# A change to a kernel

A Trainium2 kernel in raw Bass. Each change is traced through the code before it is run; then its result is given, and at the end why.

## The inputs

From the reference program:

~~~python
kernel_name = 'mk_adaln_ffn_d1_seqx_r2_412dc3'
~~~

The reference program's inputs, by name, type and shape:

~~~text
x: float32 [32, 128, 512]
itok_B_0_63: int32 [32]
L0_cond_W: float32 [64, 512, 512]
L0_cond_b: float32 [64, 512]
L0_ffn_w_gate: float32 [1536, 512]
L0_ffn_w_up: float32 [1536, 512]
L0_ffn_w_down: float32 [512, 1536]
~~~

## The kernel

This version passes the check below. Parts that the changes do not touch are left out, as marked.

~~~python
from contextlib import ExitStack
import concourse.bass as bass
from concourse import mybir
B, S, H = 32, 128, 512
CATS = 64
INNER = 1536
BLOCK = 32
P = 128
CHUNK = 512
CHUNKS = B * S // CHUNK
BPC = CHUNK // S
KH = H // P
NT = INNER // P
ROW = NT * CHUNK
PIECE_TILES = 3
PIECE = PIECE_TILES * CHUNK
Q = NT // PIECE_TILES
PIECES = Q * CHUNKS
WCOLS = INNER * H // P
WBLOCKS = WCOLS // BLOCK
TILE_BLOCKS = 512 // BLOCK
SLICES = 3
WSLICES = WCOLS // 512
BANKS = 6
PASS1 = (6, 5, 6, 5, 6, 6, 0, 0)
LEAD = 8
RING = 4
SPILLED = 19
KEPT = PIECES - SPILLED
AHEAD = 6
# ... lines 31 to 36 stand in the diff
ROUND = 1.5 * 2.0 ** 23
ROUND32 = ROUND * 32
RMAX = bass.bass_isa.ReduceOp.max
def adaln_ffn(nc, x, cats, cond_w, cond_b, w_gate, w_up, w_down, out):
    f32, f16, i16 = mybir.dt.float32, mybir.dt.float16, mybir.dt.int16
    i32, u16, bf16 = mybir.dt.int32, mybir.dt.uint16, mybir.dt.bfloat16
    ALU, ACT, AX = mybir.AluOpType, mybir.ActivationFunctionType, mybir.AxisListType
# ... lines 44 to 47 left out
    with ctx:
        arena = ctx.enter_context(nc.sbuf_tensor("arena", [P, 207 * 1024], mybir.dt.uint8))
        base = nc.sbuf_base - 207 * 1024
        def place(name, offset, shape, dt):
            return nc.alloc_sbuf_tensor_at(name, [P] + shape, dt, offset=base + offset)
        K = 1024
        wt_gate = place("wt_gate", 0, [2, KH, INNER], f16)
# ... lines 55 to 65 stand in the diff
        act_codes = place("act_codes", 0, [PIECES, PIECE], i16)
        wt_up = place("wt_up", 96 * K, [2, KH, INNER], f16)
        wt_down = place("wt_down", 120 * K, [2, NT, H], f16)
        w_ring = place("w_ring", 96 * K, [BPC, KH, H], f32)
        x_ring = place("x_ring", 128 * K, [BPC, H], f32)
# ... lines 71 to 84 stand in the diff
        o_even = place("o_even", 96 * K, [Q, 2, PIECE_TILES, CHUNK], f16)
        o_odd_head = place("o_odd_head", R + 44 * K, [Q // 2, 2, PIECE_TILES, CHUNK], f16)
        o_odd_tail = place("o_odd_tail", 0, [Q // 2, 2, PIECE_TILES, CHUNK], f16)
        gate_odd = place("gate_odd", R, [PIECE], f32)
        ocode = place("ocode", R + 6 * K, [2, PIECE], i16)
# ... lines 90 to 93 left out
        C = R + 56 * K
        wstep = place("wstep", C, [3, WBLOCKS], f32)
        wrecip = place("wrecip", C + 2304, [3, WBLOCKS], f32)
        ident32 = place("ident32", C + 4608, [P], f32)
        ident16 = place("ident16", C + 5120, [P], f16)
# ... lines 99 to 107 stand in the diff
        NS = 48
        scal = place("scal", C + 6816, [NS], f32)
        cat_id = place("cat_id", C + 7008, [B], i32)
        assert C + 7136 <= 207 * K
        def cond_chunk_at(i):
            last = isinstance(i, int) and i == CHUNKS - 1
# ... lines 114 to 120 stand in the diff
            return (j + LEAD) % PIECES
        def product_at(j):
            if j >= PIECES - RING:
# ... lines 124 to 151 left out
        psum = [ctx.enter_context(nc.psum_tensor(f"bank{n}", [P, CHUNK], f32)) for n in range(6)]
        wt_bank = ctx.enter_context(nc.psum_tensor("wt_bank", [P, 2, KH, P], f16))
        bias_bank = ctx.enter_context(nc.psum_tensor("bias_bank", [P, 512], f32))
        def down_bank(h, r):
            if h == 0:
                return psum[r][:, :]
            if r < 2:
                return psum[BPC + r][:, :]
# ... lines 160 to 182 stand in the diff
        gate_in = [sem(f"gate_in{n}") for n in range(RING)]
        code_made, sig_made, sigq_made = sem("code_made"), sem("sig_made"), sem("sigq_made")
        neg_made, mag_vector, mag_scalar = sem("neg_made"), sem("mag_vector"), sem("mag_scalar")
        product_made = sem("product_made")
        product_out = [sem(f"product_out{n}") for n in range(RING)]
        back_in = [sem(f"back_in{n}") for n in range(AHEAD)]
        act_made = sem("act_made")
        up_in = [sem(f"up_in{n}") for n in range(AHEAD)]
        umag_made, max_used = sem("umag_made"), sem("max_used")
        up_again_in = [sem(f"up_again_in{n}") for n in range(2)]
        gate_again_in = [sem(f"gate_again_in{n}") for n in range(2)]
        sgn_made, signed_made = sem("sgn_made"), sem("signed_made")
        ucode_made, prod_used = sem("ucode_made"), sem("prod_used")
        ocode_made, ohigh_made, o_ready = sem("ocode_made"), sem("ohigh_made"), sem("o_ready")
        xres_in = [sem(f"xres_in{n}") for n in range(2)]
        y_out_done = [sem(f"y_out_done{n}") for n in range(2)]
        ky_made = sem("ky_made")
        out_done, y_made, piece_used = sem("out_done"), sem("y_made"), sem("piece_used")
        third_coded, third_high, third_ready = sem("third_coded"), sem("third_high"), sem("third_ready")
        part_max, all_max = sem("part_max"), sem("all_max")
        scalar_step, scale_ready = sem("scalar_step"), sem("scale_ready")
# ... lines 204 to 206 left out
        w_mul = [scalar_column() for _ in range(3)]
        w_div = [scalar_column() for _ in range(3)]
        s_x, k_x = scalar_column(), scalar_column()
# ... lines 210 to 227 left out
        def _(sp):
            def load_x_batch(i, r, first):
# ... lines 230 to 234 left out
                sp.dma_start(x_ring[:, r, :],
                             x_flat[bass.ds(b, 1), :, :].rearrange("a s d -> (a s) d")).then_inc(x_in[r], 16)
            def load_w_batch(i, r, first):
# ... lines 238 to 240 left out
                if not first:
                    sp.wait_ge(cond_done, b - BPC + 1)
# ... lines 243 to 252 left out
            def load_chunk(i, gate_part):
                for r in range(BPC):
                    load_x_batch(i, r, False)
                    load_w_batch(i, r, False)
                    if gate_part is not None and r % 2 == 1:
                        at = SLICES * (gate_part + r // 2)
                        sp.dma_start(wf[:, at:at + SLICES, :], wg_view[:, at:at + SLICES, :]).then_inc(wgate_in, 16)
            load_chunk(1, 0)
# ... lines 261 to 274 stand in the diff
                n = gate_piece(j)
                sp.wait_ge(stage_out[n % Q % 2], stored(n, 0))
                sp.dma_start(gate_ring[:, j % RING, :], piece_rows(gate_dram, n)).then_inc(gate_in[j % RING], 16)
# ... lines 278 to 284 stand in the diff
                sp.wait_ge(code_made, j + 1)
                load_gate(j + RING)
                if 1 <= j <= SPILLED:
# ... lines 288 to 326 left out
            def finish_chunk(i, pairs_left, last):
                for r in range(BPC):
                    if r < pairs_left:
                        used = held(sp, Q * i + 2 * Q + r + 2)
                        sp.wait_ge(idx_in, 16)
                        sp.wait_ge(ucode_made, used)
                        sp.wait_ge(sgn_made, used)
# ... lines 334 to 341 left out
            with sp.Fori(0, CHUNKS - 3) as i:
                finish_chunk(i, BPC, False)
            finish_chunk(CHUNKS - 3, 1, False)
            finish_chunk(CHUNKS - 2, 0, False)
            finish_chunk(CHUNKS - 1, 0, True)
            for r in range(2):
# ... lines 348 to 360 stand in the diff
            for which in range(PROD + 1):
                over_partitions(which)
        @block.scalar
        def _(act):
            act.dma_start(cat_row[0:CATS, :], cats.rearrange("(a n) -> a n", a=1).to_broadcast([CATS, B]))\
                .then_inc(bias_in, 16)
            act.dma_start(bias_rows[0:CATS, :], cond_b).then_inc(bias_in, 16)
            def copy_xt(i, r, first):
                b = BPC * i + r
                act.wait_ge(x_turned, b + 1)
                if not first or r >= 2:
# ... lines 372 to 410 stand in the diff
                if n % PIECE_TILES == 0 and (not first or q >= 2):
                    act.wait_ge(stage_out[q % 2], done)
                    act.wait_ge(piece_maxed, Q * i + q - 1)
                act.wait_ge(tile_done, t + 1)
                nc.scalar.activation(stage[:, q % 2, n % PIECE_TILES, :], psum[n % BANKS][:, :], ACT.Copy)\
                    .then_inc(tile_copied, 1)
                if n % PIECE_TILES == PIECE_TILES - 1:
                    act.wait_ge(tile_copied, t + 1)
                    act.dma_start(piece_rows(dram, Q * i + q - side * PIECES),
# ... lines 420 to 437 stand in the diff
            for i in range(1, 4):
                gate_chunk(i, False, 1, False)
            gate_chunk(4, False, 2, True)
# ... lines 441 to 456 left out
            def code_magnitude(j):
# ... lines 458 to 460 left out
                nc.scalar.activation(cmag[:, j % 2, :], code[:, j % 2, :], ACT.Abs).then_inc(mag_scalar, 1)
            j = 0
            for c in range(CHUNKS):
                for n in range(NT):
                    copy_tile(CHUNKS + c, n, False, up_dram, 1)
# ... lines 466 to 472 stand in the diff
                        sigmoid(j)
                        if mag_by_act(j):
                            code_magnitude(j)
                        j += 1
            assert j == PIECES
            def up_magnitude(k):
                if k < 2:
                    src = stage[:, k, :, :].rearrange("p t c -> p (t c)")
                else:
                    act.wait_ge(up_in[up_slot(k - 2)], 16 * ((k - 2) // AHEAD) + 16)
                    src = up_ring[:, up_slot(k - 2), :]
                if k >= MSLOTS:
                    act.wait_ge(max_used, k - MSLOTS + 1)
                nc.scalar.activation(umag[:, k % MSLOTS, :], src, ACT.Abs, scale=k_u).then_inc(umag_made, 1)
# ... lines 487 to 489 left out
            def up_codes(i, first):
                for q in range(Q):
# ... lines 492 to 499 left out
                    nc.scalar.activation(ocode[:, q % 2, :], up_again(q), ACT.Copy, scale=k_u)\
                        .then_inc(ucode_made, 1)
            act.wait_ge(umag_made, PIECES)
            up_codes(0, True)
            with act.Fori(1, CHUNKS) as i:
# ... lines 505 to 511 stand in the diff
                if not first or r >= 2:
                    pe.wait_ge(x_copied, b - 1)
                for k in range(KH):
# ... lines 515 to 538 stand in the diff
                mm = nc.tensor.matmul(bias_bank[:, m * B:(m + 1) * B], bias_rows[0:CATS, m * P:(m + 1) * P],
                                      onehot[0:CATS, :], start=True, stop=True)
            mm.then_inc(bias_summed, 1)
            cond_chunk(0, True, False)
            with pe.Fori(1, CHUNKS - 1) as i:
                cond_chunk(i, False, False)
            cond_chunk(CHUNKS - 1, False, True)
            def tile_matmul(i, c, n, wt, first):
# ... lines 547 to 549 left out
                bank = psum[n % BANKS]
                for k in range(KH):
# ... lines 552 to 556 left out
                    nc.tensor.matmul(bank[:, :], w_hi, x_lo, start=False, stop=False)
                    mm = nc.tensor.matmul(bank[:, :], w_lo, x_hi, start=False, stop=(k == KH - 1))
                mm.then_inc(tile_done, 1)
            def gate_chunk(i):
                first = isinstance(i, int) and i == 0
# ... lines 562 to 576 stand in the diff
            for n in range(NT):
                tile_matmul(2 * CHUNKS - 1, CHUNKS - 1, n, wt_up, False)
            def down_tile(h, q, r, t):
                k, bank = PIECE_TILES * q + t, down_bank(h, r)
                o_hi, o_lo = (o_slot(h, q)[:, part, t, r * P:(r + 1) * P] for part in range(2))
# ... lines 582 to 584 left out
            def first_piece():
                for t in range(PIECE_TILES):
# ... lines 587 to 590 left out
                    for r in range(BPC):
                        mm = down_tile(0, 0, r, t)
                mm.then_inc(piece_used, 1)
            def down_quarter(i, h, q, first):
                pe.wait_ge(o_ready, Q * i + q + 1)
                for r in range(BPC):
                    if q == 0 and not first:
                        pe.wait_ge(y_made, BPC * (i - 2) + r + 1)
                    for t in range(PIECE_TILES):
                        mm = down_tile(h, q, r, t)
                    if q == Q - 1:
                        mm.then_inc(out_done, 1)
# ... lines 603 to 609 stand in the diff
                    if h == 0 and q == 0:
                        first_piece()
                    else:
# ... lines 613 to 618 left out
        def _(dve):
            steps = [0]
            def link(ins):
                steps[0] += 1
# ... lines 623 to 630 stand in the diff
                            ALU.is_equal).then_inc(onehot_made, 1)
            def weight_steps(w, which):
                link(V.tensor_scalar(wstep[:, w, :], wstep[:, w, :], 1.0 / W_QMAX, TINY, ALU.mult, ALU.max))
                link(V.reciprocal(wrecip[:, w, :], wstep[:, w, :]))
                V.tensor_reduce(pm[which], wstep[:, w, :], AX.X, ALU.max).then_inc(part_max, 1)
            def weight_scale(w, which):
# ... lines 637 to 640 left out
                link(V.tensor_scalar(tmp[2].bitcast(i32), e_i, -1.0, 268.0, ALU.mult, ALU.add))
                link(V.tensor_scalar(mul_i, tmp[2].bitcast(i32), 23, None, ALU.logical_shift_left))
                link(V.tensor_scalar(tmp[2].bitcast(i32), e_i, 14.0, None, ALU.subtract))
                steps[0] += 1
# ... lines 645 to 667 stand in the diff
                V.tensor_tensor(cond_chunk_at(i)[:, :, :, r * S:(r + 1) * S].rearrange("p a k s -> p (a k) s"),
# ... lines 669 to 680 stand in the diff
                dve.wait_ge(cond_copied, BPC * i + BPC)
                V.tensor_reduce(cond_max[:, bass.ds(i, 1)],
                                cond_chunk_at(i).rearrange("p a k s -> p (a k s)"),
# ... lines 684 to 690 stand in the diff
                V.tensor_reduce(wstep[:, 0, m * part:(m + 1) * part],
                                wf[:, SLICES * m:SLICES * (m + 1), :].rearrange("p n (g e) -> p (n g) e", e=BLOCK),
                                AX.X, ALU.max, apply_absolute_value=True).then_inc(wblocks_maxed, 1)
            def after_chunk_3(r):
                if r == 0:
                    gate_blocks(3)
                if r == 1:
                    dve.wait_ge(wblocks_maxed, KH)
# ... lines 699 to 733 stand in the diff
                dve.wait_ge(xq_ready, count)
            def x_codes(i):
                whole = cond_chunk_at(i).rearrange("p a k s -> p (a k s)")
                V.tensor_scalar(xcode[:, :], whole, k_x, None, ALU.mult).then_inc(xcode_made, 1)
                dve.wait_ge(xcode_made, i + 1)
                split_codes(i)
            def piece_max(i, q, side):
                dve.wait_ge(tile_copied, NT * (CHUNKS * side + i) + PIECE_TILES * (q + 1))
                V.tensor_reduce(tile_max[:, side, bass.ds(Q * i + q, 1)], stage[:, q % 2, :, :].rearrange("p t c -> p (t c)"),
                                AX.X, ALU.max, apply_absolute_value=True).then_inc(piece_maxed, 1)
# ... lines 744 to 750 left out
            def down_blocks(i):
                dve.wait_ge(wdown_tile_in, 16 * i + 16)
                V.tensor_reduce(wstep[:, 2, bass.ds(i * (WBLOCKS // KH), WBLOCKS // KH)],
                                wd_tile[:, :].rearrange("p (g e) -> p g e", e=BLOCK),
                                AX.X, ALU.max, apply_absolute_value=True).then_inc(wdown_maxed, 1)
            def gate_chunk(i, w):
                it = i if w == 1 else i - 4
                last = isinstance(i, int) and i == CHUNKS - 1
                if not last:
# ... lines 760 to 767 stand in the diff
                        piece_max(i, q, 0)
                if w == 1:
                    down_blocks(i)
            def late_chunk(i, w, which):
                piece_max(i, 0, 0)
                weight_steps(w, which)
# ... lines 774 to 794 stand in the diff
            dve.wait_ge(wup_in, 16)
            link(V.tensor_reduce(wstep[:, 1, :], wf[:, :, :].rearrange("p n (g e) -> p (n g) e", e=BLOCK),
                                 AX.X, ALU.max, apply_absolute_value=True))
# ... lines 798 to 809 left out
            def step_from_max(which, values, unit, step, factor, meanwhile=None):
                V.tensor_reduce(pm[which], values, AX.X, ALU.max).then_inc(part_max, 1)
# ... lines 812 to 817 left out
                V.tensor_scalar(factor, tmp[1], unit, None, ALU.mult).then_inc(scale_ready, 1)
# ... lines 819 to 824 left out
            V.tensor_copy(tmp[1], s_x).then_inc(scale_ready, 1)
            step_from_max(GATE, tile_max[:, 0, :], tmp[2], s_g, k_g)
            def code_magnitude(j):
# ... lines 828 to 830 left out
                V.tensor_scalar(cmag[:, j % 2, :], code[:, j % 2, :], -1.0, None, ALU.mult).then_inc(neg_made, 1)
                dve.wait_ge(neg_made, mags_to(j))
                V.tensor_tensor(cmag[:, j % 2, :], code[:, j % 2, :], cmag[:, j % 2, :], ALU.max).then_inc(mag_vector, 1)
            def max_step(j):
# ... lines 835 to 845 left out
                if SPILLED + RING <= j < PIECES - RING:
                    at = j - SPILLED - RING
                    dve.wait_ge(tile_done, NT * (CHUNKS + -(-(6 * at + 6) // 8)))
                V.tensor_tensor_reduce(product_at(j), cmag[:, j % 2, :], sigq[:, :], 1.0, 0.0, ALU.mult, ALU.max,
                                       p_max[:, j:j + 1]).then_inc(product_made, 1)
            def act_step(m):
                n = gate_piece((SPILLED + m) % PIECES)
                used = -(-(3 * (n + 1) - 24) // 8)
                if used > 0 and 3 * n < 80:
                    dve.wait_ge(tile_done, NT * (CHUNKS + min(used, CHUNKS - 1)))
                if m >= RING:
                    dve.wait_ge(act_made, m - 2)
                if m < KEPT:
                    src = product_at(SPILLED + m)
                else:
                    k = m - KEPT
                    dve.wait_ge(back_in[back_slot(k)], 16 * (k // AHEAD) + 16)
                    src = back_ring[:, back_slot(k), :]
                V.tensor_scalar(act_piece(n), src, k_p, None, ALU.mult).then_inc(act_made, 1)
# ... lines 865 to 894 left out
            def product_max(k):
# ... lines 896 to 898 left out
                V.tensor_tensor_reduce(junk[:, k % 2, :], act_piece(max_piece(k)), umag[:, k % MSLOTS, :], 1.0, 0.0,
                                       ALU.mult, ALU.max, o_max[:, k:k + 1]).then_inc(max_used, 1)
# ... lines 901 to 904 left out
            def signed_up(i, q):
                dve.wait_ge(ucode_made, Q * i + q + 1)
                dve.wait_ge(sgn_made, Q * i + q + 1)
                V.tensor_tensor(ocode[:, q % 2, :], ocode[:, q % 2, :], sgn[:, q % 2, :], ALU.mult).then_inc(signed_made, 1)
            step_from_max(PROD, o_max[:, :], c_o, s_o, k_o, lambda: signed_up(0, 0))
            dve.wait_ge(scale_ready, R_PROD)
            def first_codes():
                dve.wait_ge(signed_made, 1)
                for t in range(PIECE_TILES):
                    cols, last = slice(t * CHUNK, (t + 1) * CHUNK), t == PIECE_TILES - 1
                    high, low = (o_slot(0, 0)[:, part, t, :] for part in range(2))
                    V.scalar_tensor_tensor(out=ocode[:, 0, cols], in0=act_codes[:, 0, cols], scalar=k_o,
                                           in1=ocode[:, 0, cols], op0=ALU.mult, op1=ALU.mult)\
                        .then_inc(prod_used if last else third_coded, 1)
                    dve.wait_ge(prod_used if last else third_coded, 1 if last else t + 1)
                    V.tensor_scalar(high, ocode[:, 0, cols], ROUND32, ROUND32, ALU.add, ALU.subtract)\
                        .then_inc(ohigh_made if last else third_high, 1)
                    dve.wait_ge(ohigh_made if last else third_high, 1 if last else t + 1)
                    V.tensor_tensor(low, ocode[:, 0, cols], high, ALU.subtract)\
                        .then_inc(o_ready if last else third_ready, 1)
                signed_up(0, 1)
                V.tensor_scalar(k_y, s_o, w_div[2], None, ALU.mult).then_inc(ky_made, 1)
            def product_codes(i, q, h, first, last=False):
                n = Q * i + q
                high, low = (o_slot(h, q)[:, part, :, :].rearrange("p t c -> p (t c)") for part in range(2))
# ... lines 930 to 990 left out
~~~

## The check

Each version is built for the chip and then run in the instruction-level simulator with its race detector on. The run must end, and the outputs must be finite and agree with the reference within bounds. A version can fail by a data race, a semaphore race, a deadlock, NaN or inf, wrong values, a read of memory that it has not written, or a refusal by the build. The simulator fills memory that was never written with NaN and refuses most reads of bytes that still belong to an earlier tile.

## Change 1, to the kernel above

~~~diff
--- before.py
+++ after.py
@@ -31,6 +31,7 @@
 PASS2 = {5: (0, 0, 3, 4), 6: (4, 4, 4, 4), 7: (4, 4, 1, 0)}
 MSLOTS = 4
 ACT_MAG = 3
+TURNED = 7
 ACT_QMAX = 32767.0
 W_QMAX = 7.0
 TINY = 1e-12
@@ -55,11 +56,13 @@
         prod_ring = place("prod_ring", 0, [RING, PIECE], f32)
         prod_kept = place("prod_kept", 24 * K, [KEPT - 2 * RING, PIECE], f32)
         cond_head = place("cond_head", 24 * K, [CHUNKS - 1, KH, CHUNK], f32)
-        xq_head = place("xq_head", 24 * K, [CHUNKS - 1, 2, KH, CHUNK], f16)
+        xq_head = place("xq_head", 24 * K, [CHUNKS - 1, KH, 2, CHUNK], f16)
         bias_rows = place("bias_rows", 80 * K, [H], f32)
         onehot = place("onehot", 82 * K, [B], f32)
         xcode = place("xcode", 84 * K, [KH * CHUNK], i16)
         wd_tile = place("wd_tile", 88 * K, [INNER], f32)
+        ramp = place("ramp", 94 * K, [32], f32)
+        ramp_turned = place("ramp_turned", 94 * K + 128, [32], f32)
         code = place("code", 80 * K, [2, PIECE], i16)
         sigq = place("sigq", 86 * K, [PIECE], u16)
         cmag = place("cmag", 89 * K, [2, PIECE], i16)
@@ -71,14 +74,13 @@
         xt = place("xt", 136 * K, [2, KH, S], f32)
         R = 144 * K
         wf = place("wf", R, [WSLICES, 512], f32)
-        ws = place("ws", R + 24 * K, [SLICES, 512], f32)
-        wparts = place("wparts", R + 30 * K, [SLICES, 2, 512], f16)
+        wparts = place("wparts", R + 24 * K, [WSLICES, 2, 512], f16)
         stage = place("stage", R + 36 * K, [2, PIECE_TILES, CHUNK], f32)
         gate_ring = place("gate_ring", R, [RING, PIECE], f32)
         sig = place("sig", R + 24 * K, [2, PIECE], f32)
         back_ring = place("back_ring", R, [AHEAD, PIECE], f32)
         cond_last = place("cond_last", R + 48 * K, [1, KH, CHUNK], f32)
-        xq_last = place("xq_last", R + 48 * K, [1, 2, KH, CHUNK], f16)
+        xq_last = place("xq_last", R + 48 * K, [1, KH, 2, CHUNK], f16)
         up_ring = place("up_ring", R, [AHEAD, PIECE], f32)
         umag = place("umag", 96 * K, [MSLOTS, PIECE], i16)
         junk = place("junk", 108 * K, [2, PIECE], bf16)
@@ -99,9 +101,8 @@
         bias = place("bias", C + 5376, [B, KH], f32)
         cat_f = place("cat_f", C + 5888, [B], f32)
         cat_row = place("cat_row", C + 6016, [B], i32)
-        part_i = place("part_i", C + 6144, [1], i32)
         part_f = place("part_f", C + 6176, [1], f32)
-        cond_max = place("cond_max", C + 6208, [CHUNKS + 1], f32)
+        cond_max = place("cond_max", C + 6208, [CHUNKS + 2], f32)
         tile_max = place("tile_max", C + 6272, [2, PIECES + 1], f32)
         p_max = place("p_max", C + 6560, [PIECES], f32)
         o_max = place("o_max", C + 6688, [PIECES], f32)
@@ -114,7 +115,7 @@
             return cond_last[:, 0:1, :, :] if last else cond_head[:, bass.ds(i, 1), :, :]
         def xq_at(i, part):
             last = isinstance(i, int) and i == CHUNKS - 1
-            return xq_last[:, 0:1, part, :, :] if last else xq_head[:, bass.ds(i, 1), part, :, :]
+            return xq_last[:, 0:1, :, part, :] if last else xq_head[:, bass.ds(i, 1), :, part, :]
         def act_piece(n):
             return act_codes[:, bass.ds(n, 1), :].rearrange("p a n -> p (a n)")
         def gate_piece(j):
@@ -160,23 +161,32 @@
             if r == 2:
                 return wt_bank[:, :, :, :].rearrange("p h k n -> p (h k n)").bitcast(f32)
             return bias_bank[:, :]
+        TURN_BANKS = (wt_bank, bias_bank, psum[5], psum[4], psum[3], psum[2])
+        def turn_bank(n):
+            bank = TURN_BANKS[n if n < len(TURN_BANKS) else n % 2]
+            if bank is wt_bank:
+                return wt_bank[:, :, :, :]
+            return bank[:, :].bitcast(f16).rearrange("p (h k n) -> p h k n", h=2, k=KH)
         def sem(name):
             return ctx.enter_context(nc.semaphore(name))
         idx_in, bias_in, wgate_in, wup_in = sem("idx_in"), sem("bias_in"), sem("wgate_in"), sem("wup_in")
         w_in = [sem(f"w_in{n}") for n in range(BPC)]
         x_in = [sem(f"x_in{n}") for n in range(BPC)]
-        consts, idents = sem("consts"), sem("idents")
+        ident_made, kx_made = sem("ident_made"), sem("kx_made")
         onehot_made, bias_summed, bias_ready = sem("onehot_made"), sem("bias_summed"), sem("bias_ready")
         x_turned, x_copied = sem("x_turned"), sem("x_copied")
         cond_done, cond_copied = sem("cond_done"), sem("cond_copied")
+        last_half_done, last_half_copied = sem("last_half_done"), sem("last_half_copied")
         w_scaled, w_rounded, w_stepped = sem("w_scaled"), sem("w_rounded"), sem("w_stepped")
         w_high, w_low = sem("w_high"), sem("w_low")
+        w_turned, w_copied = sem("w_turned"), sem("w_copied")
         wt_ready = [sem(f"wt_ready{n}") for n in range(SLICES)]
         wscale_ready = sem("wscale_ready")
         wblocks_maxed = sem("wblocks_maxed")
         wdown_tile_in, wdown_maxed = sem("wdown_tile_in"), sem("wdown_maxed")
         wdown_in = [sem(f"wdown_in{m}") for m in range(KH)]
         xcode_made, xhigh_made, xq_ready = sem("xcode_made"), sem("xhigh_made"), sem("xq_ready")
+        xcode_scalar = sem("xcode_scalar")
         tile_done, tile_copied, piece_maxed = sem("tile_done"), sem("tile_copied"), sem("piece_maxed")
         part_maxed = sem("part_maxed")
         stage_out = [sem(f"stage_out{n}") for n in range(2)]
@@ -261,14 +271,14 @@
             load_chunk(2, 2)
             with sp.Fori(3, CHUNKS) as i:
                 load_chunk(i, None)
-            sp.wait_ge(w_stepped, WSLICES)
+            sp.wait_ge(w_low, WSLICES)
             sp.dma_start(wf[:, :, :], wu_view).then_inc(wup_in, 16)
             with sp.Fori(0, KH) as m:
                 sp.wait_ge(idx_in, 16)
                 sp.wait_ge(wdown_maxed, m + 1)
                 sp.dma_start(wd_tile[:, :], wd_view[:, bass.ds(m, 1), :].rearrange("p a i -> p (a i)"))\
                     .then_inc(wdown_tile_in, 16)
-            sp.wait_ge(w_stepped, 2 * WSLICES)
+            sp.wait_ge(w_low, 2 * WSLICES)
             for m in range(KH):
                 sp.dma_start(wf_down[:, m, :], wd_view[:, m, :]).then_inc(wdown_in[m], 16)
             def load_gate(j):
@@ -278,7 +288,7 @@
             def store_product(j):
                 sp.wait_ge(product_made, j + 1)
                 sp.dma_start(piece_rows(prod_dram, j), prod_ring[:, j % RING, :]).then_inc(product_out[j % RING], 16)
-            sp.wait_ge(w_scaled, 3 * WSLICES)
+            sp.wait_ge(w_low, 3 * WSLICES)
             for j in range(RING):
                 load_gate(j)
             for j in range(PIECES - RING):
@@ -348,13 +358,6 @@
                 sp.wait_ge(y_out_done[r], 16 * B // 2)
         @block.gpsimd
         def _(pool):
-            nc.gpsimd.iota(part_i[:, :], pattern=[[0, 1]], base=0, channel_multiplier=1).then_inc(consts, 1)
-            nc.gpsimd.memset(ident32[:, :], 0.0).then_inc(idents, 1)
-            nc.gpsimd.memset(ident16[:, :], 0.0).then_inc(idents, 1)
-            pool.wait_ge(idents, 2)
-            for ident in (ident32, ident16):
-                nc.gpsimd.affine_select(out=ident[:, :], in_=ident[:, :], compare_op=ALU.not_equal, fill=1.0,
-                                        base=0, pattern=[[-1, P]], channel_multiplier=1).then_inc(idents, 1)
             def over_partitions(which):
                 pool.wait_ge(part_max, which + 1)
                 nc.gpsimd.partition_all_reduce(am[which], pm[which], P, RMAX).then_inc(all_max, 1)
@@ -372,39 +375,49 @@
                     act.wait_ge(cond_done, b - 1)
                 nc.scalar.activation(xt[:, r % 2, :, :], psum[4 + r % 2][:, :].rearrange("p (k s) -> p k s", k=KH),
                                      ACT.Copy).then_inc(x_copied, 1)
-            def high_part(w, it, j, first):
-                n = WSLICES * w + SLICES * it + j
-                act.wait_ge(w_stepped, n + 1)
-                if not first:
-                    act.wait_ge(wt_ready[j], 32 * (KH * w + it))
-                nc.scalar.activation(wparts[:, j, 0, :], ws[:, j, :], ACT.Copy, scale=w_mul[w])\
-                    .then_inc(w_high, 1)
+            def high_part(w, n, slot, used):
+                act.wait_ge(w_stepped, WSLICES * w + n + 1)
+                if used:
+                    act.wait_ge(wt_ready[slot], used)
+                nc.scalar.activation(wparts[:, bass.ds(slot, 1), 0, :].rearrange("p a c -> p (a c)"),
+                                     wf[:, bass.ds(n, 1), :].rearrange("p a c -> p (a c)"),
+                                     ACT.Copy, scale=w_mul[w]).then_inc(w_high, 1)
+            def copy_wt(n):
+                act.wait_ge(w_turned, n + 1)
+                nc.scalar.activation(wt_gate[:, :, :, n * P:(n + 1) * P], turn_bank(n), ACT.Copy).then_inc(w_copied, 1)
             def turn_wt(w, it, j):
                 n = WSLICES * w + SLICES * it + j
                 act.wait_ge(w_low, n + 1)
                 for h in range(2):
-                    if w < 2:
-                        dst = (wt_gate, wt_up)[w][:, h, :, bass.ds((SLICES * it + j) * P, P)]
+                    if w == 1:
+                        dst = wt_up[:, h, :, bass.ds((SLICES * it + j) * P, P)]
                     else:
                         dst = wt_down[:, h, 4 * j:4 * j + 4, bass.ds(it * P, P)]
                     act.dma_start(dst, wparts[:, j, h, :], transpose=True).then_inc(wt_ready[j], 16)
-            def cond_chunk(i, first, weights, first_slice=False):
+            def cond_chunk(i, first, weights=None):
                 for r in range(BPC):
                     copy_xt(i, r, first)
-                    if weights and r == 0 and not first_slice:
-                        turn_wt(0, i - 5, SLICES - 1)
-                    if weights and r >= 1:
-                        high_part(0, i - 4, r - 1, first_slice)
-                    if weights and r >= 2:
-                        turn_wt(0, i - 4, r - 2)
-            cond_chunk(0, True, False)
+                    if weights is not None and r >= weights:
+                        high_part(0, BPC * (i - 4) + r - 1, BPC * (i - 4) + r - 1, 0)
+            cond_chunk(0, True)
             with act.Fori(1, 4) as i:
-                cond_chunk(i, False, False)
+                cond_chunk(i, False)
             act.wait_ge(wscale_ready, 1)
-            cond_chunk(4, False, True, True)
-            for i in range(5, CHUNKS):
-                cond_chunk(i, False, True)
-            turn_wt(0, KH - 1, SLICES - 1)
+            cond_chunk(4, False, 1)
+            with act.Fori(5, CHUNKS - 1) as i:
+                cond_chunk(i, False, 0)
+            for r in range(BPC):
+                copy_xt(CHUNKS - 1, r, False)
+                if r == 0:
+                    high_part(0, WSLICES - 1, WSLICES - 1, 0)
+            for n in range(2):
+                copy_wt(n)
+            act.wait_ge(kx_made, 1)
+            for k in range(1, KH):
+                nc.scalar.activation(xcode[:, k * CHUNK:(k + 1) * CHUNK], cond_head[:, 0, k, :], ACT.Copy, scale=k_x)\
+                    .then_inc(xcode_scalar, 1)
+            for n in range(2, TURNED):
+                copy_wt(n)
             def copy_tile(i, n, first, dram, side):
                 q, t = n // PIECE_TILES, NT * i + n
                 done = 16 * (Q // 2) * i + 16 * (q // 2)
@@ -420,18 +433,21 @@
                                   stage[:, q % 2, :, :].rearrange("p t c -> p (t c)")).then_inc(stage_out[q % 2], 16)
             def gate_chunk(i, first, w, late):
                 it = i if w == 1 else i - 4
+                used = 32 * (KH * (w - 1) + it)
                 for n in range(NT):
                     copy_tile(i, n, first, gate_dram, 0)
+                    if first and n < WSLICES - TURNED:
+                        copy_wt(TURNED + n)
                     if late:
                         if n == 7:
                             act.wait_ge(wscale_ready, w + 1)
                         if 7 <= n < 7 + SLICES:
-                            high_part(w, it, n - 7, False)
+                            high_part(w, n - 7, n - 7, used)
                         if n >= NT - SLICES:
                             turn_wt(w, it, n - NT + SLICES)
                     else:
                         if n % 4 == 1:
-                            high_part(w, it, n // 4, False)
+                            high_part(w, SLICES * it + n // 4, n // 4, used)
                         if n % 4 == 3:
                             turn_wt(w, it, n // 4)
             gate_chunk(0, True, 1, True)
@@ -466,7 +482,7 @@
                     if j < PIECES and due(PASS1[c], n, NT):
                         if j == 0:
                             for w_slot in range(SLICES):
-                                act.wait_ge(wt_ready[w_slot], 96 * KH)
+                                act.wait_ge(wt_ready[w_slot], 64 * KH)
                             gate_code(0)
                         if j + 1 < PIECES:
                             gate_code(j + 1)
@@ -505,7 +521,7 @@
                 up_codes(i, False)
         @block.tensor
         def _(pe):
-            pe.wait_ge(idents, 4)
+            pe.wait_ge(ident_made, 1)
             def turn_x(i, r, first):
                 b = BPC * i + r
                 pe.wait_ge(x_in[r], 16 * i + 16)
@@ -515,24 +531,43 @@
                     mm = nc.tensor.transpose(psum[4 + r % 2][:, k * S:(k + 1) * S],
                                              x_ring[:, r, k * P:(k + 1) * P], ident32[:, :])
                 mm.then_inc(x_turned, 1)
-            def cond_matmul(i, r, first):
+            def cond_matmul(i, r, first, last=False):
                 b = BPC * i + r
                 pe.wait_ge(x_copied, b + 1)
                 pe.wait_ge(w_in[r], 16 * i + 16)
                 if not first:
                     pe.wait_ge(cond_copied, b - BPC + 1)
+                if last:
+                    pe.wait_ge(cond_copied, B - BPC + 1)
                 for m in range(KH):
+                    bank = psum[0] if last and m < KH // 2 else psum[r]
                     for k in range(KH):
-                        mm = nc.tensor.matmul(psum[r][:, m * S:(m + 1) * S], w_ring[:, r, k, m * P:(m + 1) * P],
+                        mm = nc.tensor.matmul(bank[:, m * S:(m + 1) * S], w_ring[:, r, k, m * P:(m + 1) * P],
                                               xt[:, r % 2, k, :], start=(k == 0), stop=(k == KH - 1))
+                    if last and m == KH // 2 - 1:
+                        mm.then_inc(last_half_done, 1)
                 mm.then_inc(cond_done, 1)
+            def turn_w(n):
+                pe.wait_ge(w_low, n + 1)
+                if n >= len(TURN_BANKS):
+                    pe.wait_ge(w_copied, n - 5 if n < len(TURN_BANKS) + 2 else n - 1)
+                elif TURN_BANKS[n] is psum[3]:
+                    pe.wait_ge(cond_copied, B)
+                elif TURN_BANKS[n] is psum[2]:
+                    pe.wait_ge(cond_copied, B - 1)
+                elif TURN_BANKS[n] is psum[4] or TURN_BANKS[n] is psum[5]:
+                    pe.wait_ge(x_copied, B)
+                for h in range(2):
+                    for k in range(KH):
+                        mm = nc.tensor.transpose(turn_bank(n)[:, h, k, :], wparts[:, n, h, k * P:(k + 1) * P], ident16[:, :])
+                mm.then_inc(w_turned, 1)
             def cond_chunk(i, first, last):
                 for r in range(BPC):
                     if r < BPC - 1:
                         turn_x(i, r + 1, first)
                     elif not last:
                         turn_x(i + 1, 0, False)
-                    cond_matmul(i, r, first)
+                    cond_matmul(i, r, first, last and r == BPC - 1)
             turn_x(0, 0, True)
             pe.wait_ge(onehot_made, 1)
             for m in range(KH):
@@ -562,15 +597,20 @@
                 if not first:
                     pe.wait_ge(xq_ready, KH + i)
                 for n in range(NT):
+                    if first:
+                        pe.wait_ge(w_copied, max(n + 1, 6 - 2 * (n - 2) if n == 2 else 0))
                     tile_matmul(i, i, n, wt_gate, first)
-            for j in range(SLICES):
-                pe.wait_ge(wt_ready[j], 32 * KH)
+                    if first and n < WSLICES - TURNED:
+                        turn_w(TURNED + n)
+            pe.wait_ge(ident_made, 2)
+            for n in range(TURNED):
+                turn_w(n)
             gate_chunk(0)
             with pe.Fori(1, CHUNKS - 1) as i:
                 gate_chunk(i)
             gate_chunk(CHUNKS - 1)
             for j in range(SLICES):
-                pe.wait_ge(wt_ready[j], 64 * KH)
+                pe.wait_ge(wt_ready[j], 32 * KH)
             with pe.Fori(0, CHUNKS - 1) as i:
                 for n in range(NT):
                     tile_matmul(CHUNKS + i, i, n, wt_up, False)
@@ -603,7 +643,7 @@
                 if q < Q - 1:
                     mm.then_inc(piece_used, 1)
             for j in range(SLICES):
-                pe.wait_ge(wt_ready[j], 96 * KH)
+                pe.wait_ge(wt_ready[j], 64 * KH)
             pe.wait_ge(tile_copied, 2 * NT * CHUNKS)
             for h in range(2):
                 for q in range(Q):
@@ -623,8 +663,22 @@
                 ins.then_inc(scalar_step, 1)
                 dve.wait_ge(scalar_step, steps[0])
             V = nc.vector
-            dve.wait_ge(consts, 1)
-            link(V.tensor_copy(part_f[:, :], part_i[:, :]))
+            link(V.memset(ramp[:, 0:1], 0.0))
+            link(V.memset(ident32[:, :], 0.0))
+            for n in (1, 2, 4, 8, 16):
+                link(V.tensor_scalar(ramp[:, n:2 * n], ramp[:, 0:n], float(n), None, ALU.add))
+            link(V.transpose(ramp_turned[:, :], ramp[:, :]))
+            for g in range(P // 32):
+                mine = slice(32 * g, 32 * g + 32)
+                done = V.tensor_scalar(ident32[mine, mine], ramp[mine, :], ramp_turned[mine, 0:1], None, ALU.is_equal)
+                if g < P // 32 - 1:
+                    link(done)
+            done.then_inc(ident_made, 1)
+            dve.wait_ge(ident_made, 1)
+            for g in range(CATS // 32):
+                mine = slice(32 * g, 32 * g + 32)
+                link(V.tensor_scalar(part_f[mine, :], ramp_turned[mine, 0:1], 32.0 * g, None, ALU.add))
+            V.tensor_copy(ident16[:, :], ident32[:, :]).then_inc(ident_made, 1)
             dve.wait_ge(bias_in, 32)
             link(V.tensor_copy(cat_f[0:CATS, :], cat_row[0:CATS, :]))
             V.tensor_scalar(onehot[0:CATS, :], cat_f[0:CATS, :], part_f[0:CATS, 0:1], None,
@@ -645,23 +699,23 @@
                 V.tensor_scalar(div_i, tmp[2].bitcast(i32), 23, None, ALU.logical_shift_left).then_inc(scalar_step, 1)
                 dve.wait_ge(scalar_step, steps[0])
                 V.tensor_copy(tmp[0], am[which]).then_inc(wscale_ready, 1)
-            def blocks(a, w, it, j):
-                at = (SLICES * it + j) * TILE_BLOCKS
-                return a[:, w, bass.ds(at, TILE_BLOCKS)].unsqueeze(2).to_broadcast([P, TILE_BLOCKS, BLOCK])
-            def quantise_slice(w, it, j):
-                n = WSLICES * w + SLICES * it + j
-                src = wf[:, bass.ds(SLICES * it + j, 1), :].rearrange("p a (g e) -> p (a g) e", e=BLOCK)
-                dst = ws[:, j, :].rearrange("p (g e) -> p g e", e=BLOCK)
-                V.tensor_tensor(dst, src, blocks(wrecip, w, it, j), ALU.mult).then_inc(w_scaled, 1)
-                dve.wait_ge(w_scaled, n + 1)
-                V.tensor_scalar(ws[:, j, :], ws[:, j, :], ROUND, ROUND, ALU.add, ALU.subtract).then_inc(w_rounded, 1)
-                dve.wait_ge(w_rounded, n + 1)
-                V.tensor_tensor(dst, dst, blocks(wstep, w, it, j), ALU.mult).then_inc(w_stepped, 1)
-            def low_part(w, it, j):
-                n = WSLICES * w + SLICES * it + j
-                dve.wait_ge(w_high, n + 1)
-                V.scalar_tensor_tensor(out=wparts[:, j, 1, :], in0=ws[:, j, :], scalar=w_mul[w], in1=wparts[:, j, 0, :],
-                                       op0=ALU.mult, op1=ALU.subtract).then_inc(w_low, 1)
+            def blocks(a, w, n):
+                return a[:, w, bass.ds(n * TILE_BLOCKS, TILE_BLOCKS)].unsqueeze(2).to_broadcast([P, TILE_BLOCKS, BLOCK])
+            def quantise_slice(w, n):
+                count = WSLICES * w + n + 1
+                flat = wf[:, bass.ds(n, 1), :].rearrange("p a c -> p (a c)")
+                by_block = wf[:, bass.ds(n, 1), :].rearrange("p a (g e) -> p (a g) e", e=BLOCK)
+                V.tensor_tensor(by_block, by_block, blocks(wrecip, w, n), ALU.mult).then_inc(w_scaled, 1)
+                dve.wait_ge(w_scaled, count)
+                V.tensor_scalar(flat, flat, ROUND, ROUND, ALU.add, ALU.subtract).then_inc(w_rounded, 1)
+                dve.wait_ge(w_rounded, count)
+                V.tensor_tensor(by_block, by_block, blocks(wstep, w, n), ALU.mult).then_inc(w_stepped, 1)
+            def low_part(w, n, slot):
+                dve.wait_ge(w_high, WSLICES * w + n + 1)
+                dve.wait_ge(w_stepped, WSLICES * w + n + 1)
+                high, low = (wparts[:, bass.ds(slot, 1), h, :].rearrange("p a c -> p (a c)") for h in range(2))
+                V.scalar_tensor_tensor(out=low, in0=wf[:, bass.ds(n, 1), :].rearrange("p a c -> p (a c)"),
+                                       scalar=w_mul[w], in1=high, op0=ALU.mult, op1=ALU.subtract).then_inc(w_low, 1)
             def add_bias(i, r):
                 b = BPC * i + r
                 dve.wait_ge(cond_done, b + 1)
@@ -669,12 +723,13 @@
                                 psum[r][:, :].rearrange("p (k s) -> p k s", k=KH),
                                 bias[:, bass.ds(b, 1), :].rearrange("p a k -> p (a k)").unsqueeze(2).to_broadcast([P, KH, S]),
                                 ALU.add).then_inc(cond_copied, 1)
-            def cond_chunk(i, weights, between=None):
+            def cond_chunk(i, weights=None, between=None):
                 for r in range(BPC):
-                    if weights and r < SLICES:
-                        quantise_slice(0, i - 4, r)
-                    if weights and r >= 1:
-                        low_part(0, i - 4, r - 1)
+                    if weights is not None:
+                        n = BPC * (i - 4) + r
+                        quantise_slice(0, n)
+                        if r >= weights:
+                            low_part(0, n - 2, n - 2)
                     add_bias(i, r)
                     if between:
                         between(r)
@@ -684,7 +739,7 @@
                                 AX.X, ALU.max, apply_absolute_value=True)
             dve.wait_ge(bias_summed, 1)
             link(V.tensor_copy(bias[:, :, :], bias_bank[:, 0:KH * B].rearrange("p (k b) -> p b k", k=KH)))
-            cond_chunk(0, False)
+            cond_chunk(0)
             def gate_blocks(m):
                 dve.wait_ge(wgate_in, 16 * m + 16)
                 part = WBLOCKS // KH
@@ -699,35 +754,47 @@
                     weight_steps(0, WG)
                 if r == 3:
                     weight_scale(0, WG)
-            cond_chunk(1, False, lambda r: gate_blocks(0) if r == 3 else None)
-            cond_chunk(2, False, lambda r: gate_blocks(r // 2 + 1) if r % 2 == 1 else None)
-            cond_chunk(3, False, after_chunk_3)
-            with dve.Fori(4, CHUNKS - 1) as i:
-                cond_chunk(i, True)
-            def last_max(r):
-                if r >= BPC - 2:
-                    dve.wait_ge(cond_copied, B - BPC + r + 1)
-                    old = (BPC - 1) * S
-                    cols = slice(0, old) if r == BPC - 2 else slice(old, CHUNK)
-                    at = CHUNKS - 1 if r == BPC - 2 else CHUNKS
-                    link(V.tensor_reduce(cond_max[:, at:at + 1], cond_last[:, 0, :, cols], AX.XY, ALU.max,
-                                         apply_absolute_value=True))
-            for r in range(BPC):
-                if r < SLICES:
-                    quantise_slice(0, CHUNKS - 5, r)
-                if r >= 1:
-                    low_part(0, CHUNKS - 5, r - 1)
+            cond_chunk(1, None, lambda r: gate_blocks(0) if r == 3 else None)
+            cond_chunk(2, None, lambda r: gate_blocks(r // 2 + 1) if r % 2 == 1 else None)
+            cond_chunk(3, None, after_chunk_3)
+            cond_chunk(4, 2)
+            with dve.Fori(5, CHUNKS - 1) as i:
+                cond_chunk(i, 0)
+            def last_max(at, cols, ks=slice(0, KH)):
+                link(V.tensor_reduce(cond_max[:, at:at + 1], cond_last[:, 0, ks, cols], AX.XY, ALU.max,
+                                     apply_absolute_value=True))
+            old = (BPC - 1) * S
+            for r in range(BPC - 1):
+                if r < 2:
+                    low_part(0, WSLICES - 2 + r, WSLICES - 2 + r)
                 add_bias(CHUNKS - 1, r)
-                last_max(r)
+            dve.wait_ge(cond_copied, B - 1)
+            last_max(CHUNKS - 1, slice(0, old))
+            for half in range(2):
+                ks = slice(half * KH // 2, (half + 1) * KH // 2)
+                if half == 0:
+                    dve.wait_ge(last_half_done, 1)
+                else:
+                    dve.wait_ge(cond_done, B)
+                V.tensor_tensor(cond_last[:, 0, ks, old:CHUNK],
+                                psum[half * (BPC - 1)][:, ks.start * S:ks.stop * S].rearrange("p (k s) -> p k s", s=S),
+                                bias[:, B - 1, ks].unsqueeze(2).to_broadcast([P, KH // 2, S]),
+                                ALU.add).then_inc(cond_copied if half else last_half_copied, 1)
+                if half == 0:
+                    dve.wait_ge(last_half_copied, 1)
+                else:
+                    dve.wait_ge(cond_copied, B)
+                last_max(CHUNKS + half, slice(old, CHUNK), ks)
             V.tensor_reduce(pm[COND], cond_max[:, :], AX.X, ALU.max).then_inc(part_max, 1)
             dve.wait_ge(all_max, COND + 1)
             link(V.tensor_scalar(s_x, am[COND], 1.0 / ACT_QMAX, TINY, ALU.mult, ALU.max))
-            link(V.reciprocal(k_x, s_x))
+            V.reciprocal(k_x, s_x).then_inc(kx_made, 1)
+            dve.wait_ge(kx_made, 1)
             def split_codes(i, k=None):
                 ks = slice(0, KH) if k is None else slice(k, k + 1)
-                code = xcode[:, ks.start * CHUNK:ks.stop * CHUNK]
+                code = xcode[:, ks.start * CHUNK:ks.stop * CHUNK].rearrange("p (k s) -> p k s", s=CHUNK)
                 count = KH + i if k is None else k + 1
-                high, low = (xq_at(i, h)[:, :, ks, :].rearrange("p a k s -> p (a k s)") for h in range(2))
+                high, low = (xq_at(i, h)[:, :, ks, :].rearrange("p a k s -> p (a k) s") for h in range(2))
                 V.tensor_scalar(high, code, ROUND32, ROUND32, ALU.add, ALU.subtract).then_inc(xhigh_made, 1)
                 dve.wait_ge(xhigh_made, count)
                 V.tensor_tensor(low, code, high, ALU.subtract).then_inc(xq_ready, 1)
@@ -760,8 +827,8 @@
                     x_codes(i + 1)
                 for q in range(Q):
                     if q < SLICES:
-                        quantise_slice(w, it, q)
-                        low_part(w, it, q)
+                        quantise_slice(w, SLICES * it + q)
+                        low_part(w, SLICES * it + q, q)
                     if last and q == Q - 1:
                         last_piece_max(0)
                     else:
@@ -774,21 +841,22 @@
                 weight_scale(w, which)
                 if w == 2:
                     dve.wait_ge(wdown_in[KH - 1], 16)
-                quantise_slice(w, 0, 0)
+                quantise_slice(w, 0)
                 piece_max(i, 1, 0)
-                quantise_slice(w, 0, 1)
-                quantise_slice(w, 0, 2)
+                quantise_slice(w, 1)
+                quantise_slice(w, 2)
                 low_part(w, 0, 0)
                 piece_max(i, 2, 0)
-                low_part(w, 0, 1)
-                low_part(w, 0, 2)
+                low_part(w, 1, 1)
+                low_part(w, 2, 2)
                 piece_max(i, 3, 0)
                 if w == 1:
                     down_blocks(i)
-            V.tensor_scalar(xcode[:, :], cond_head[:, 0, :, :].rearrange("p k s -> p (k s)"), k_x, None, ALU.mult)\
-                .then_inc(xcode_made, 1)
+            V.tensor_scalar(xcode[:, 0:CHUNK], cond_head[:, 0, 0, :], k_x, None, ALU.mult).then_inc(xcode_made, 1)
             dve.wait_ge(xcode_made, 1)
             for k in range(KH):
+                if k:
+                    dve.wait_ge(xcode_scalar, k)
                 split_codes(0, k)
             V.tensor_copy(tmp[0], s_x).then_inc(wdown_maxed, 1)
             x_codes(1)
~~~

### Trace

1. Hunks, in order.
- TURNED = 7.
- xq_head/xq_last become [KH, 2, CHUNK]; new ramp and ramp_turned at 94K.
- ws is gone; wparts grows to 12 slots at R+24K.
- part_i is gone; cond_max has 10 columns. xq_at indexing follows the layout.
- turn_bank is added; semaphores ident_made, kx_made, last_half_*, w_turned, w_copied and xcode_scalar are added; consts and idents go.
- SP waits on w_low instead of w_stepped/w_scaled.
- Pool loses iota and the identities.
- ACT: high_part reads wf, copy_wt is new, turn_wt is left for w = 1 and 2, and ACT makes three quarters of the first xcode.
- PE: turn_w is new, and the last cond matmul is split over psum[0] and psum[3].
- DVE: constants, in-place quantise, split last bias, split_codes shapes.

2. Placement. wd_tile ends at 88K + 6144 = 94K; ramp is 94K..+128, ramp_turned +128..+256; w_ring starts at 96K. wparts: 12 × 2 KiB = R+24K..R+48K, and cond_last starts at R+48K. stage at R+36K is wparts slots 6..11, so it now overlaps live data (step 8). cond_max: 6208 + 40 = 6248, below tile_max at 6272.

3. Constants. Column 0 of ramp is zeroed, then doubled by linked adds to 0..31. DVE transposes 32×32 blocks, as the Trainium skill states for VectorE, so ramp_turned[32g+p, 0] = p. `is_equal` over ident32[mine, mine] gives the diagonal, the memset being linked before. All operands of each piece start in one quadrant. The first three pieces are linked, the fourth raises ident_made to 1, and DVE waits for that. part_f gets p%32 + 32g on 64 partitions, all that onehot reads. ident16 raises ident_made to 2; PE waits 1 before turn_x and 2 before turn_w.

4. Slices of w = 0. DVE: chunk 4 quantises 0..3 and lows 0, 1; chunk 5 quantises 4..7, lows 2..5; chunk 6 quantises 8..11, lows 6..9; chunk 7 lows 10, 11. ACT: chunk 4 highs 0..2, chunk 5 3..6, chunk 6 7..10, chunk 7 11. All twelve occur in order, so the counts n+1 hold.
Can they block each other? low_part(0) sits before add_bias(4,2) and needs high_part(0), which follows copy_xt(4,1). That needs cond_done 16 and x_turned 18. cond_matmul(3,3) needs from DVE only cond_copied 12, already past. In chunk 7, low_part(11) precedes add_bias(7,1) and needs only copy_xt(7,0) first. No cycle.

5. In-place wf. Reloading earlier than the last read? Both high_part and low_part read wf; low_part waits w_high, so w_low 12, 24 and 36 cover both readers. SP waits exactly those before the wup load, the wf_down load and gate_ring. DVE waits w_stepped before low_part reads its own write.

6. PSUM for turn_w 0..6: wt_bank, bias_bank, 5, 4, 3, 2, wt_bank. bias_bank's DVE copy is ordered by earlier cond_copied waits on PE. psum[5] and psum[4] wait x_copied 32; psum[3] waits cond_copied 32; psum[2] waits 31, whose last reader was b = 30. Turn 6 waits w_copied 1, turn 7 waits 2, turn 8 waits n-1 = 7 (copy of 6), turn 11 waits 10 (copy of 9). Each covers the former user of the bank.
Tiles: tile 2 waits max(3, 6) = 6, covering copies from banks 2..5; tile 11 waits 12. Tile n always waits n+1, so wt_gate's slice n is copied.
Each output is 128 f16 at a 256-byte offset, dtype equal to the input, so the pairing of 2-byte transposes described by the Trainium skill lands aligned.

7. ACT order: copies 0, 1, kx_made, xcode quarters, copies 2..6, then copy_tile(0), copy_wt(7), and so on. PE: turns 0..6, tile 0, turn 7, tile 1, turn 8 (needs 7), tile 2, turn 9 (needs copy 7, after copy_tile 0), turn 10 (copy 8, after copy_tile 1), turn 11 (copy 9). Turn 4's cond_copied 32 does not depend on kx_made. The chain moves.

8. Does stage overwrite an unturned slot? copy_tile(0,n) for n = 0..5 writes slot 6+n. Turn 6 precedes tile 0; turn 7 follows tile 0 and precedes tile 1; turn 11 precedes tile 5. copy_tile waits tile_done n+1, and the Trainium skill says MATMULs start and complete in program order. The overlap closes by that wait.

9. Slots 0..2 reused for w = 1. At it = 0, `used` = 0, so no wait on wt_ready; high_part(1, 0) comes at n = 7, after ACT's copy_wt(0..2) waited w_turned. For w = 2, it = 0, used = 128 = four rounds of two 16s. PE waits 32·KH = 128 for wt_up and 64·KH = 256 for wt_down; sig waits 256 before it overwrites slots 0..5. The removed 32·KH share belonged to w = 0.

10. Last chunk. PE waits cond_copied 29 before m = 0, 1 go into psum[0], so b = 28's read is done; m = 2, 3 go to psum[3]. DVE reads columns 0..255 of psum[0] after last_half_done and 256..511 of psum[3] after cond_done 32: different banks. cond_copied runs 28 + 3 + 1 = 32. cond_max columns 7, 8, 9 are all written before the reduce over ten.

11. First codes. xq_head chunk 0 shares bytes with cond_head chunk 0. In the new layout, k takes bytes 2048k..2048k+2047 in both. split_codes(0, k) therefore overwrites only quarter k, after xcode_made for k = 0 or `dve.wait_ge(xcode_scalar, k)`; ACT's read is complete by then. x_codes(1) overwrites xcode after xq_ready waits.
For a whole chunk, (a k) merges with step 1024 and a of one; the single-k slice merges two size-1 dims. The earlier layout also merged a size-1 a of unequal step. tile_matmul's use of xq_at is left out, but the returned shape is unchanged.

12. gate_chunk(0) with late_chunk: ACT's n = 7 waits wscale_ready 2, after piece_max 0, which needs tile_copied 3. copy_tile 9 waits piece_maxed 2, ahead of which DVE needs tile_copied 6 and quantise 0. low_part(0) needs high at n = 7. No cycle.

13. Weighing. No fault follows from the printed lines. The riskiest new access is stage over wparts 6..11, closed by `act.wait_ge(tile_done, t + 1)` with turn_w placed between tiles; next is codes over cond_head, closed by xcode_scalar. Residual doubt is in the left-out lines and builder acceptance of V.transpose on f32. The forecast is a pass.

Verdict before the run: it passes the check (chance of passing: 84 in 100).

### Result

The version passed the check.

## Why change 1 passed

A near version failed with a data race:

~~~text
RaceCondition: Single-core race (core 0)
WRITE(xq_head_53) without proper synchronization with prior op READ(cond_head_52) which is Activation instruction #50, but this WRITE is only synchronized with Activation instructions through #46.
Prior Instruction I-1161 : ACT Activation out=[dt.int16@xcode_56_set+1024:[[2048, 128], [1, 512]]] in=[dt.float32@cond_head_52_set+1024:[[14336, 128], [1, 512]], 0, dt.float32@scal_101_set+23:[[48, 128], [1, 1]], 0] func=ActivationFunctionType.Copy  update:S[xcode_scalar]++1
[cut]
~~~

From that version to this one:

~~~diff
--- before.py
+++ after.py
@@ -57,5 +57,5 @@
         prod_kept = place("prod_kept", 24 * K, [KEPT - 2 * RING, PIECE], f32)
         cond_head = place("cond_head", 24 * K, [CHUNKS - 1, KH, CHUNK], f32)
-        xq_head = place("xq_head", 24 * K, [CHUNKS - 1, 2, KH, CHUNK], f16)
+        xq_head = place("xq_head", 24 * K, [CHUNKS - 1, KH, 2, CHUNK], f16)
         bias_rows = place("bias_rows", 80 * K, [H], f32)
         onehot = place("onehot", 82 * K, [B], f32)
@@ -81,5 +81,5 @@
         back_ring = place("back_ring", R, [AHEAD, PIECE], f32)
         cond_last = place("cond_last", R + 48 * K, [1, KH, CHUNK], f32)
-        xq_last = place("xq_last", R + 48 * K, [1, 2, KH, CHUNK], f16)
+        xq_last = place("xq_last", R + 48 * K, [1, KH, 2, CHUNK], f16)
         up_ring = place("up_ring", R, [AHEAD, PIECE], f32)
         umag = place("umag", 96 * K, [MSLOTS, PIECE], i16)
@@ -116,5 +116,5 @@
         def xq_at(i, part):
             last = isinstance(i, int) and i == CHUNKS - 1
-            return xq_last[:, 0:1, part, :, :] if last else xq_head[:, bass.ds(i, 1), part, :, :]
+            return xq_last[:, 0:1, :, part, :] if last else xq_head[:, bass.ds(i, 1), :, part, :]
         def act_piece(n):
             return act_codes[:, bass.ds(n, 1), :].rearrange("p a n -> p (a n)")
@@ -793,7 +793,7 @@
             def split_codes(i, k=None):
                 ks = slice(0, KH) if k is None else slice(k, k + 1)
-                code = xcode[:, ks.start * CHUNK:ks.stop * CHUNK]
+                code = xcode[:, ks.start * CHUNK:ks.stop * CHUNK].rearrange("p (k s) -> p k s", s=CHUNK)
                 count = KH + i if k is None else k + 1
-                high, low = (xq_at(i, h)[:, :, ks, :].rearrange("p a k s -> p (a k s)") for h in range(2))
+                high, low = (xq_at(i, h)[:, :, ks, :].rearrange("p a k s -> p (a k) s") for h in range(2))
                 V.tensor_scalar(high, code, ROUND32, ROUND32, ALU.add, ALU.subtract).then_inc(xhigh_made, 1)
                 dve.wait_ge(xhigh_made, count)
~~~

The easiest place to break is the first chunk's codes. `xq_head` and `cond_head` both start at `24 * K`. After `kx_made`, ACT reads quarters 1 to 3 of `cond_head` into `xcode` while DVE already writes `xq_head`. With `[CHUNKS - 1, KH, 2, CHUNK]`, quarter k's high and low parts fill bytes 2048k to 2048k + 2047, exactly the `cond_head` quarter k. `dve.wait_ge(xcode_scalar, k)` therefore follows the ACT read of every byte that `split_codes(0, k)` writes.

In the near version, `[CHUNKS - 1, 2, KH, CHUNK]` put part h of quarter k at 4096h + 1024k. The low part of k = 0 began at byte 4096, which is quarter 2, before any `xcode_scalar` wait. The message's read, Activation #50 (I-1161), starts at `cond_head` float 1024, byte 4096, and the write to `xq_head` was synchronized only through #46. The writer's line is cut, but only the low parts of k = 0 and k = 1 lie in quarter 2. The low part of k = 1 follows `dve.wait_ge(xcode_scalar, 1)`, raised by the ACT read directly before #50, so a write synchronized only through #46 is the low part of k = 0.

The rule comes from the message: a write must be ordered after an earlier read of the same bytes. On a chip an early write would corrupt quarter 2 before ACT reads it (not run).

The trace in hindsight. The forecast was right. Step 11 decided it: "k takes bytes 2048k..2048k+2047 in both", closed by `xcode_scalar`. Step 13 ranked the `stage` overlap with `wparts` first and the codes over `cond_head` second; the near run broke at the second. Step 12 rests on the left-out DVE call of `late_chunk`, and step 11 on the left-out use of `xq_at` in `tile_matmul`. The pass settles for the build and simulator the doubts about those lines and about builder acceptance of `V.transpose`; it settles nothing about the chip.

To carry over. When one engine overwrites a buffer piece by piece while another still reads an alias of it, compute the byte range of every written part, low as well as high, and check that each piece's wait covers the reads of exactly those bytes.
